# Per-phase schedules of the Vector, Pool and Tensor engines rewritten as tables of named steps, with some steps moved

A Trainium2 kernel in raw Bass, reviewed for correctness before it was run.

## The reference

~~~python
import numpy as np
import jax
import jax.numpy as jnp
def _softmax(x, axis=-1):
    return jax.nn.softmax(x, axis=axis)
def _gelu(x):
    return jax.nn.gelu(x, approximate=True)
def _silu(x):
    return jax.nn.silu(x)
def _sigmoid(x):
    return jax.nn.sigmoid(x)
def _layernorm(x, axis=-1, eps=1e-05):
    m = jnp.mean(x, axis=axis, keepdims=True)
    v = jnp.var(x, axis=axis, keepdims=True)
    return (x - m) / jnp.sqrt(v + eps)
def _scatter_add(tgt, idx, src, axis=0):
    return tgt.at[idx].add(src)
def _segment_sum(src, seg, n):
    return jax.ops.segment_sum(src, seg, n)
kernel_name = 'mk_sandwich_d1_jaxref_r8_8b7ca4'
def setup_inputs(seed: int=0):
    np.random.seed(seed)
    _w = jnp.asarray
    def _L0_attn_setup():
        import jax, jax.numpy as jnp
        import numpy as np
        GROUP_SIZE = 64
        NUM_HEADS = 16
        NUM_KV_HEADS = 4
        ROPE_BASE = 10000.0
        def rms_norm(x):
            eps = jnp.asarray(jnp.finfo(x.dtype).eps, x.dtype)
            return x * jax.lax.rsqrt(jnp.mean(x * x, axis=-1, keepdims=True) + eps)
        def ternary_weight(w, g=GROUP_SIZE):
            wb = w.astype(jnp.bfloat16)
            wg = wb.reshape(-1, g)
            scale = jnp.clip(jnp.mean(jnp.abs(wg), axis=-1, keepdims=True), 1e-08)
            q = jnp.clip(jnp.round(wg / scale), -1, 1)
            wq = (q * scale).reshape(w.shape)
            return wb + jax.lax.stop_gradient(wq - wb)
        def ternary_linear(x, w):
            wt = ternary_weight(w).astype(x.dtype)
            return x @ wt.T
        def apply_rotary_emb(x, cos, sin):
            half = x.shape[-1] // 2
            x1, x2 = (x[..., :half], x[..., half:])
            return jnp.concatenate((x1 * cos + x2 * sin, x1 * -sin + x2 * cos), axis=-1)
        def rotary_tables(seq_len, head_dim, dtype):
            inv_freq = 1.0 / ROPE_BASE ** (jnp.arange(0, head_dim, 2, dtype=jnp.float32) / head_dim)
            freqs = jnp.outer(jnp.arange(seq_len, dtype=jnp.float32), inv_freq)
            cos = jnp.cos(freqs)[None, :, None, :].astype(dtype)
            sin = jnp.sin(freqs)[None, :, None, :].astype(dtype)
            return (cos, sin)
        key = jax.random.key(seed)
        k1, k2, k3 = jax.random.split(key, 3)
        dim = 128
        q_size = NUM_HEADS * (dim // NUM_HEADS)
        kv_size = NUM_KV_HEADS * (dim // NUM_HEADS)
        return {'x': jax.random.normal(k1, (2, 256, dim), dtype=jnp.float32), 'w_qkv': jax.random.normal(k2, (q_size + 2 * kv_size, dim), dtype=jnp.float32) * 0.02, 'w_proj': jax.random.normal(k3, (dim, dim), dtype=jnp.float32) * 0.02, 'q_gain': jnp.ones((NUM_HEADS,), dtype=jnp.float32)}
    _L0_attn_in = _L0_attn_setup()
    def _L0_ffn_setup():
        import jax, jax.numpy as jnp
        import numpy as np
        E = 8
        D = 128
        F = 512
        S, B = (256, 2)
        LN_EPS = 1e-05
        def _moe_forward(input_features, centroids, ln_g, ln_b, W1, b1, W2, b2):
            s, b, d = input_features.shape
            x = jnp.swapaxes(input_features, 0, 1).reshape(-1, d)
            logits = x.astype(jnp.float32) @ centroids.astype(jnp.float32).T
            assign = jnp.argmax(logits, axis=-1)
            onehot = jax.nn.one_hot(assign, E, dtype=x.dtype)
            disp = jnp.einsum('te,td->etd', onehot, x)
            mu = disp.mean(-1, keepdims=True)
            var = disp.var(-1, keepdims=True)
            xn = (disp - mu) * jax.lax.rsqrt(var + LN_EPS)
            xn = xn * ln_g[:, None, :] + ln_b[:, None, :]
            h = jax.nn.relu(jnp.einsum('etd,edf->etf', xn, W1) + b1[:, None, :])
            y = jnp.einsum('etf,efd->etd', h, W2) + b2[:, None, :]
            y = disp + y
            out = jnp.einsum('te,etd->td', onehot, y)
            return jnp.swapaxes(out.reshape(b, s, d), 0, 1)
        key = jax.random.key(seed)
        ks = jax.random.split(key, 8)
        scale_in = 1.0 / np.sqrt(D)
        scale_ff = 1.0 / np.sqrt(F)
        return {'input_features': jax.random.normal(ks[0], (S, B, D), dtype=jnp.float32), 'centroids': jax.random.normal(ks[1], (E, D), dtype=jnp.float32) * scale_in, 'ln_g': jnp.ones((E, D), dtype=jnp.float32), 'ln_b': jnp.zeros((E, D), dtype=jnp.float32), 'W1': jax.random.normal(ks[2], (E, D, F), dtype=jnp.float32) * scale_in, 'b1': jax.random.normal(ks[3], (E, F), dtype=jnp.float32) * 0.01, 'W2': jax.random.normal(ks[4], (E, F, D), dtype=jnp.float32) * scale_ff, 'b2': jax.random.normal(ks[5], (E, D), dtype=jnp.float32) * 0.01}
    _L0_ffn_in = _L0_ffn_setup()
    _d = {'L0_attn_x': _L0_attn_in['x'], 'L0_attn_w_qkv': _L0_attn_in['w_qkv'], 'L0_attn_w_proj': _L0_attn_in['w_proj'], 'L0_attn_q_gain': _L0_attn_in['q_gain'], 'L0_ffn_centroids': _L0_ffn_in['centroids'], 'L0_ffn_ln_g': _L0_ffn_in['ln_g'], 'L0_ffn_ln_b': _L0_ffn_in['ln_b'], 'L0_ffn_W1': _L0_ffn_in['W1'], 'L0_ffn_b1': _L0_ffn_in['b1'], 'L0_ffn_W2': _L0_ffn_in['W2'], 'L0_ffn_b2': _L0_ffn_in['b2']}
    _x0 = _d['L0_attn_x']
    _d['L0_attn_x'] = jax.random.normal(jax.random.fold_in(jax.random.key(seed), 1), (8, 512, 128), dtype=_x0.dtype)
    del _x0
    return _d
def reference(L0_attn_x, L0_attn_w_qkv, L0_attn_w_proj, L0_attn_q_gain, L0_ffn_centroids, L0_ffn_ln_g, L0_ffn_ln_b, L0_ffn_W1, L0_ffn_b1, L0_ffn_W2, L0_ffn_b2):
    def _L0_attn_ref(x, w_qkv, w_proj, q_gain):
        import jax, jax.numpy as jnp
        import numpy as np
        GROUP_SIZE = 64
        NUM_HEADS = 16
        NUM_KV_HEADS = 4
        ROPE_BASE = 10000.0
        def rms_norm(x):
            eps = jnp.asarray(jnp.finfo(x.dtype).eps, x.dtype)
            return x * jax.lax.rsqrt(jnp.mean(x * x, axis=-1, keepdims=True) + eps)
        def ternary_weight(w, g=GROUP_SIZE):
            wb = w.astype(jnp.bfloat16)
            wg = wb.reshape(-1, g)
            scale = jnp.clip(jnp.mean(jnp.abs(wg), axis=-1, keepdims=True), 1e-08)
            q = jnp.clip(jnp.round(wg / scale), -1, 1)
            wq = (q * scale).reshape(w.shape)
            return wb + jax.lax.stop_gradient(wq - wb)
        def ternary_linear(x, w):
            wt = ternary_weight(w).astype(x.dtype)
            return x @ wt.T
        def apply_rotary_emb(x, cos, sin):
            half = x.shape[-1] // 2
            x1, x2 = (x[..., :half], x[..., half:])
            return jnp.concatenate((x1 * cos + x2 * sin, x1 * -sin + x2 * cos), axis=-1)
        def rotary_tables(seq_len, head_dim, dtype):
            inv_freq = 1.0 / ROPE_BASE ** (jnp.arange(0, head_dim, 2, dtype=jnp.float32) / head_dim)
            freqs = jnp.outer(jnp.arange(seq_len, dtype=jnp.float32), inv_freq)
            cos = jnp.cos(freqs)[None, :, None, :].astype(dtype)
            sin = jnp.sin(freqs)[None, :, None, :].astype(dtype)
            return (cos, sin)
        bsz, seqlen, dim = x.shape
        head_dim = dim // NUM_HEADS
        q_size = NUM_HEADS * head_dim
        kv_size = NUM_KV_HEADS * head_dim
        qkv = ternary_linear(x, w_qkv)
        q = qkv[..., :q_size].reshape(bsz, seqlen, NUM_HEADS, head_dim)
        k = qkv[..., q_size:q_size + kv_size].reshape(bsz, seqlen, NUM_KV_HEADS, head_dim)
        v = qkv[..., q_size + kv_size:].reshape(bsz, seqlen, NUM_KV_HEADS, head_dim)
        q, k = (rms_norm(q), rms_norm(k))
        cos, sin = rotary_tables(seqlen, head_dim, q.dtype)
        q = apply_rotary_emb(q, cos, sin)
        k = apply_rotary_emb(k, cos, sin)
        q = q * q_gain.astype(q.dtype)[None, None, :, None]
        rep = NUM_HEADS // NUM_KV_HEADS
        kr = jnp.repeat(k, rep, axis=2)
        vr = jnp.repeat(v, rep, axis=2)
        scale = 1.0 / jnp.sqrt(jnp.asarray(head_dim, q.dtype))
        scores = jnp.einsum('bqhd,bkhd->bhqk', q, kr) * scale
        causal = jnp.tril(jnp.ones((seqlen, seqlen), dtype=bool))
        scores = jnp.where(causal[None, None], scores, jnp.asarray(-jnp.inf, scores.dtype))
        probs = jax.nn.softmax(scores, axis=-1)
        y = jnp.einsum('bhqk,bkhd->bqhd', probs, vr).reshape(bsz, seqlen, dim)
        return ternary_linear(rms_norm(y), w_proj)
    def _L0_ffn_ref(input_features, centroids, ln_g, ln_b, W1, b1, W2, b2):
        import jax, jax.numpy as jnp
        import numpy as np
        E = 8
        D = 128
        F = 512
        S, B = (256, 2)
        LN_EPS = 1e-05
        def _moe_forward(input_features, centroids, ln_g, ln_b, W1, b1, W2, b2):
            s, b, d = input_features.shape
            x = jnp.swapaxes(input_features, 0, 1).reshape(-1, d)
            logits = x.astype(jnp.float32) @ centroids.astype(jnp.float32).T
            assign = jnp.argmax(logits, axis=-1)
            onehot = jax.nn.one_hot(assign, E, dtype=x.dtype)
            disp = jnp.einsum('te,td->etd', onehot, x)
            mu = disp.mean(-1, keepdims=True)
            var = disp.var(-1, keepdims=True)
            xn = (disp - mu) * jax.lax.rsqrt(var + LN_EPS)
            xn = xn * ln_g[:, None, :] + ln_b[:, None, :]
            h = jax.nn.relu(jnp.einsum('etd,edf->etf', xn, W1) + b1[:, None, :])
            y = jnp.einsum('etf,efd->etd', h, W2) + b2[:, None, :]
            y = disp + y
            out = jnp.einsum('te,etd->td', onehot, y)
            return jnp.swapaxes(out.reshape(b, s, d), 0, 1)
        return _moe_forward(input_features, centroids, ln_g, ln_b, W1, b1, W2, b2)
    x = L0_attn_x
    x = x + _layernorm(_L0_attn_ref(_layernorm(x, axis=-1), L0_attn_w_qkv, L0_attn_w_proj, L0_attn_q_gain), axis=-1)
    x = x + _layernorm(_L0_ffn_ref(_layernorm(x, axis=-1), L0_ffn_centroids, L0_ffn_ln_g, L0_ffn_ln_b, L0_ffn_W1, L0_ffn_b1, L0_ffn_W2, L0_ffn_b2), axis=-1)
    return x
_drawn_inputs = setup_inputs
def setup_inputs(seed=0):
    import zlib
    import numpy as np
    out = dict(_drawn_inputs(seed))
    spreads = {'L0_attn_q_gain': (1.0, 0.2), 'L0_ffn_ln_g': (1.0, 0.2), 'L0_ffn_ln_b': (0.0, 0.329)}
    factors = {'L0_ffn_b1': 23.153, 'L0_ffn_b2': 8.0}
    for name, (base, spread) in spreads.items():
        noise = np.random.default_rng([zlib.crc32(name.encode()), seed]).standard_normal(out[name].shape)
        drawn = base * np.exp(spread * noise) if base else spread * noise
        out[name] = jnp.asarray(drawn.astype(out[name].dtype))
    for name, factor in factors.items():
        out[name] = (out[name] * factor).astype(out[name].dtype)
    return out
~~~

## The kernel before

This version passed the check below.

Parts that the change does not touch are left out, as marked.

~~~python
import concourse.bass as bass
from concourse import mybir
from contextlib import ExitStack
F32 = mybir.dt.float32
BF16 = mybir.dt.bfloat16
I32 = mybir.dt.int32
U32 = mybir.dt.uint32
ALU = mybir.AluOpType
ACT = mybir.ActivationFunctionType
AX = mybir.AxisListType
P = 128
BATCHES, SEQ, DIM = 8, 512, 128
HEADS, KV, HD = 16, 4, 8
REP = HEADS // KV
TB = SEQ // P
TILES = BATCHES * TB
QK = (HEADS + KV) * HD
QKV = QK + KV * HD
GROUP = 64
EXPERTS, FF = 8, 512
FB = FF // P
LN_EPS = 1e-5
RMS_EPS = 1.1920928955078125e-07
RSQRT_MAGIC = 0x5F3759DF
SCALE_MIN = 1.0011717677116394e-08
PARTS = 3
Q_PART = [0, 1, 2, 0, 1, 0]
K_PART = [0, 0, 0, 1, 1, 2]
SHIFT_ROW = HD * len(Q_PART)
KROWS = 96
GAIN_BOUND = 8.0
SCORES = 1280
SEG = [0, 512, 1024, 896]
DIAG = [(0, 512, 3), (896, 0, 1)]
ROW_X, ROW_U, ROW_R, ROW_ID, ROW = 0, DIM, 2 * DIM, 2 * DIM + 1, 2 * DIM + 2
TOKENS = BATCHES * SEQ
CAP = TOKENS + P
SORTED = TOKENS // P + EXPERTS - 1
STEP = 3
STEPS = SORTED // STEP
NO_TOKEN = 1 << 20
T_ID, T_TRI, T_COS, T_SIN = 0, 128, 256, 256 + TB * QK
T_PREF = T_SIN + TB * QK
T_BASE = T_PREF + EXPERTS
T_S = T_BASE + EXPERTS
T_ALL = T_S + SORTED
DRAINED_BY = {"Y2": "dve", "P0": "act", "P1": "dve", "P2": "dve", "Y3": "dve", "O0": "act", "O1": "act",
              "Y0": "dve", "P3": "dve", "P4": "dve", "O2": "act", "Y1": "dve", "O3": "dve", "O4": "dve"}
AT_HEAD = {-1: ["P0"], 0: ["Y2"], 1: ["P1"], 2: ["P2"], 4: ["Y3"], 6: ["O0"], 7: ["O1"], 8: ["Y0"],
           11: ["P3"], 12: ["P4", "Y1"], 13: ["O2"], 14: ["O3"], 15: ["O4"]}
FULL = [s for h in sorted(AT_HEAD) for s in AT_HEAD[h]]
PRO, FIRST, LOOP, LAST, END = range(5)
ORDER = {PRO: [s for s in FULL if s[0] == "P"],
         FIRST: [s for s in FULL if s[0] == "P" or s in ("Y0", "Y1")],
         LOOP: FULL,
         LAST: [s for s in FULL if s[0] != "P"],
         END: [s for s in FULL if s[0] == "O" or s in ("Y2", "Y3")]}
LOOPS = BATCHES - 2
MIXED = {PRO: 1, FIRST: 1, LOOP: LOOPS, LAST: 1, END: 1}
def base(per_phase, phase, i):
    done = sum(per_phase[p] * MIXED[p] for p in range(phase))
    return done + per_phase[phase] * (i - 1) if phase == LOOP else done
def counts(of):
    return {p: sum(1 for s in ORDER[p] if of(s)) for p in ORDER}
MISC = counts(lambda s: True)
BY = {e: counts(lambda s, e=e: DRAINED_BY[s] == e) for e in ("dve", "act")}
HEADS_IN = {PRO: 0, FIRST: HEADS, LOOP: HEADS, LAST: HEADS, END: 0}
PV_IN = {PRO: 0, FIRST: KV - 1, LOOP: KV, LAST: KV, END: 1}
YT_IN = {PRO: 0, FIRST: 2, LOOP: 4, LAST: 4, END: 2}
POST_IN = {PRO: 0, FIRST: 0, LOOP: 1, LAST: 1, END: 1}
PREP_IN = {PRO: 1, FIRST: 1, LOOP: 1, LAST: 0, END: 0}
# ... lines 72 to 83 left out
def sandwich(nc, x, w_qkv, w_proj, q_gain, centroids, ln_g, ln_b, W1, b1, W2, b2, tables, out):
    rows = nc.dram_tensor("rows_by_expert", [EXPERTS * CAP, ROW], F32).ap()
    out_rows = out.rearrange("b s d -> (b s) d")
    ctx = ExitStack()
    with ctx:
        def sb(name, shape, dt=F32):
            return ctx.enter_context(nc.sbuf_tensor(name, shape, dt))
        def sem(name):
            return ctx.enter_context(nc.semaphore(name))
# ... lines 93 to 99 left out
        PAD = TILES + TB
        x_all = sb("x_all", [P, PAD, DIM])
        tok_all = sb("tok_all", [P, TILES], I32)
        row_out = sb("row_out", [P, TB, ROW])
        w1 = sb("w1", [P, EXPERTS * FF])
# ... lines 105 to 162 left out
        NWB = 5
# ... lines 164 to 210 left out
        ps = ctx.enter_context(nc.psum_tensor("ps", [P, 4096], F32))
        BANK = 512
# ... lines 213 to 341 left out
        YT_ORDER = {PRO: [], FIRST: [0, 1], LOOP: [2, 3, 0, 1], LAST: [2, 3, 0, 1], END: [2, 3]}
# ... lines 343 to 348 left out
        def _(sp):
# ... lines 350 to 354 left out
            sp.dma_start(w_raw3[:, 3:5, :], wp_v).then_inc(loaded_w, 16)
            sp.dma_start(x_all[:, 0:TB, :], x_v[:, 0:TB, :]).then_inc(loaded_x, 16)
            sp.dma_start(table[:], tables).then_inc(loaded_t, 16)
            sp.dma_start(x_all[:, TB:2 * TB, :], x_v[:, TB:2 * TB, :]).then_inc(loaded_t, 16)
# ... lines 359 to 362 left out
            sp.dma_start(rows8[:, 3, :], b1.rearrange("e (f p) -> (e f) p", p=P)).then_inc(loaded_t, 16)
            sp.dma_start(x_all[:, 2 * TB:TILES, :], x_v[:, 2 * TB:, :]).then_inc(loaded_moe, 16)
            sp.dma_start(w1[:].rearrange("p (e f) -> p e f", e=EXPERTS),
                         W1.rearrange("e d f -> d e f")).then_inc(loaded_moe, 16)
# ... lines 367 to 371 left out
            def move(phase, i, half):
# ... lines 373 to 379 left out
                if phase == LOOP:
                    sp.wait_ge(scores_ready, base(HEADS_IN, phase, i))
                for step, q_parts in (("P3", (0, 1)), ("P4", (2,))):
                    e, v = drained_after(phase, i, step)
# ... lines 384 to 393 left out
            for e in range(EXPERTS):
                first = sp.value_load(fill_i[0:1, e:e + 1], min_val=0, max_val=EXPERTS * CAP - P)
                sp.dma_start(rows[bass.ds(first, P), :], fill[:]).then_inc(filled, 16)
            sp.wait_ge(filled, 16 * EXPERTS)
            sp.wait_ge(scattered, 16 * TILES)
            sorted_loads(sp)
        def sorted_pool(pool):
# ... lines 401 to 441 left out
        def _(pool):
# ... lines 443 to 465 left out
            def body(phase, i, half):
                if phase == LOOP:
                    pool.sem_clear(step_pool)
                    done[0] = 0
                prep, post = PREP_IN[phase], POST_IN[phase]
                p_now = base(PREP_IN, phase, i) + 1
                o_now = base(POST_IN, phase, i) + 1
                def x_stats(n, lo, hi):
                    hold(pool, x_var, n)
                    rsqrt(x_rstd[:, lo:hi], x_mv[:, lo:hi, 1], 1.0, LN_EPS, hi - lo, x_rstd_ready)
                def mask(h):
                    n = base(HEADS_IN, phase, i) + h + 1
                    hold(pool, exp_done, n)
                    for first, step, blocks in DIAG:
                        a = probs[:, h % (2 * REP), first:first + P]
                        v = bass.AP(a.tensor, a.offset, [a.ap[0], [step, blocks], [1, P]])
                        nc.gpsimd.affine_select(out=v, in_=v, compare_op=ALU.is_ge, fill=0.0, base=0,
                                                pattern=[[0, blocks], [1, P]], channel_multiplier=-1
                                                ).then_inc(masked, 1)
                def square_qk():
                    hold(pool, qk_copied, p_now)
                    nc.gpsimd.tensor_tensor(sq[:], qk, qk, ALU.mult).then_inc(qk_sq, 1)
                def square_y():
                    hold(pool, yn_ready, o_now)
                    yv = yn[:].rearrange("p t h d -> p t (h d)")
                    nc.gpsimd.tensor_tensor(ysq[:], yv, yv, ALU.mult).then_inc(ysq_ready, 1)
                def rstd_z():
                    hold(pool, y_ms_ready, o_now)
                    link(nc.gpsimd.tensor_scalar(y_ms[:], y_ms[:], LN_EPS / DIM, LN_EPS * RMS_EPS,
                                                 ALU.mult, ALU.add))
                    settle()
                    hold(pool, z_var, o_now)
                    link(nc.gpsimd.tensor_tensor(z_rstd[:], y_ms[:], z_mv[:, :, 1], ALU.add))
                    settle()
                    nc.gpsimd.tensor_tensor(z_rstd[:], z_rstd[:], minus_half[:, 0:TB], ALU.pow
                                            ).then_inc(z_rstd_ready, 1)
                def rstd_x2():
                    hold(pool, x2_var, o_now)
                    rsqrt(x2_rstd[:], x2_mv[:, :, 1], 1.0, LN_EPS, TB, x2_rstd_ready)
                    hold(pool, x2_rstd_ready, o_now)
                    link(nc.gpsimd.tensor_tensor(u_var[:], x2_rstd[:], x2_rstd[:], ALU.mult))
                    settle()
                    link(nc.gpsimd.tensor_tensor(u_var[:], u_var[:], x2_mv[:, :, 1], ALU.mult))
                    settle()
                    rsqrt(u_var[:], u_var[:], 1.0, LN_EPS, TB, u_rstd_ready)
                def scatter():
                    hold(pool, slot_ready, o_now)
                    for t in range(TB):
                        nc.gpsimd.indirect_dma_start(
                            out=rows, out_offset=bass.IndirectOffsetOnAxis(ap=slot[:, t:t + 1], axis=0),
                            in_=row_out[:, t, :], in_offset=None).then_inc(scattered, 16)
                if phase == PRO:
                    x_stats(1, 0, 2 * TB)
                heads = range(HEADS) if HEADS_IN[phase] else []
                side = {3: [square_qk] * prep, 5: [square_y] * post, 9: [rstd_z] * post,
                        12: [rstd_x2] * post, 15: [scatter] * post}
                if phase == FIRST:
                    side[13] = [lambda: x_stats(2, 2 * TB, TILES)]
                for h in range(HEADS):
                    if h in heads:
                        mask(h)
                    for f in side.get(h, []):
                        f()
            iterations(pool, body)
            sorted_pool(pool)
        def sorted_act(act):
            act.wait_ge(plan_ready, 1)
            def body(s):
                ex = experts_of(act, s)
                for t in range(STEP):
                    act.wait_ge(h_ps_ready, s.n * STEP + t + 1)
                    if not s.starts(2):
                        act.wait_ge(y_ps_ready, (s.n - 2) * STEP + t + 1)
                    for f in range(FB):
                        o = (2 + t) * BANK + f * P
                        nc.scalar.activation(hid[:, s.at + t, f * P:(f + 1) * P], ps[:, o:o + P], ACT.Relu,
                                             bias=b1_t[:, bass.ds(ex[t] * FB + f, 1)]).then_inc(hid_ready, 1)
            each_step(act, body)
        @block.scalar
        def _(act):
            def body(phase, i, half):
                def copy_y(g):
                    n = base(YT_IN, phase, i) + YT_ORDER[phase].index(g) + 1
                    act.wait_ge(pv_done, n)
                    if not (isinstance(n, int) and n == 1):
                        act.wait_ge(misc_ready, prev_y(phase, i, g))
                    nc.scalar.copy(yt[:], y_ps).then_inc(yt_copied, 1)
                def exp(h):
                    n = base(HEADS_IN, phase, i) + h
                    act.wait_ge(scores_ready, n + 1)
                    if h % REP == 0 and not (phase == FIRST and h < 2 * REP):
                        act.wait_ge(pv_done, (i * KV + h // REP) - 1)
                    s0 = (h % 2) * 3 * BANK
                    nc.scalar.activation(probs[:, h % (2 * REP), :], ps[:, s0:s0 + SCORES], ACT.Exp
                                         ).then_inc(exp_done, 1)
                def drain(step, dst):
# ... lines 562 to 566 left out
                for h in range(-1, HEADS):
                    if h >= 0 and h % REP == 0:
                        g = (h // REP - 2) % KV
                        if g in YT_ORDER[phase]:
                            copy_y(g)
                    if h >= 0 and HEADS_IN[phase]:
                        exp(h)
                    for step in AT_HEAD.get(h, []):
                        if DRAINED_BY[step] == "act" and step in ORDER[phase]:
                            drain(step, copies[step])
            iterations(act, body)
# ... lines 578 to 614 left out
        def _(pe):
# ... lines 616 to 624 left out
            BLOCKS = REP * TB
            def guard(phase, i, half):
# ... lines 627 to 629 left out
                with pe.Fori(0, KV) as g:
                    for r in range(REP):
                        for t in range(TB):
# ... lines 633 to 635 left out
                            nc.tensor.matmul(ps[:, t * BANK:t * BANK + P * (t + 1)],
                                             q_block.rearrange("p a s -> p (a s)"),
                                             keys.rearrange("p a s -> p (a s)"),
                                             start=True, stop=True).then_inc(guard_scores, 1)
                hold(pe, guard_parts, i + 1)
                for t in range(TB):
# ... lines 642 to 645 left out
            def body(phase, i, half):
# ... lines 647 to 668 left out
                def values(g, j):
# ... lines 670 to 673 left out
                    if j == 0:
                        pe.wait_ge(masked, 2 * REP * (n + 1))
                        if not (isinstance(n, int) and n == 0):
                            pe.wait_ge(yt_copied, n)
# ... lines 678 to 694 left out
                def p_step(k):
# ... lines 696 to 703 left out
                    elif k in (1, 2):
                        if k == 1:
                            emptied("P0")
                            if phase == PRO:
                                pe.wait_ge(wt_copied, 1)
                        for t in range(2):
                            tt = 2 * (k - 1) + t
                            last = nc.tensor.matmul(m[:, t * QKV:(t + 1) * QKV], xnt[:, tt * P:(tt + 1) * P],
                                                    wt_qkv[:], start=True, stop=True)
                    else:
                        if k == 3:
                            pe.wait_ge(parts_ready, n)
                        mb = m.bitcast(BF16)
                        for c in range(2 if k == 3 else 1):
                            for t in range(TB):
                                o = (c * TB + t) * P
                                last = nc.tensor.transpose(mb[:, o:o + P], parts[:, c if k == 3 else 2, t, 0:P],
                                                           ident_b[:])
                        if k == 4:
# ... lines 723 to 727 left out
                def o_step(k):
# ... lines 729 to 737 left out
                    elif k == 1:
                        emptied("O0")
                        for t in range(TB):
                            last = nc.tensor.matmul(m[:, t * P:(t + 1) * P], ynt[:, t * P:(t + 1) * P],
                                                    wt_proj[:], start=True, stop=True)
                    elif k == 2:
                        pe.wait_ge(u_ready, n)
                        for t in range(TB):
                            last = nc.tensor.transpose(m[:, t * P:(t + 1) * P],
                                                       row_out[:, t, ROW_U:ROW_U + DIM], ident)
                    elif k == 3:
                        emptied("O2")
                        for t in range(TB):
                            last = nc.tensor.matmul(m[:, t * EXPERTS:(t + 1) * EXPERTS],
                                                    xnt[:, t * P:(t + 1) * P], cent_t[:], start=True, stop=True)
                    else:
                        pe.wait_ge(onehot_ready, n)
                        for t in range(TB + 1):
                            o = m[:, t * EXPERTS:(t + 1) * EXPERTS]
                            for b in range(t):
                                last = nc.tensor.matmul(o, ones_b[:], onehot[:, b, :], start=(b == 0),
                                                        stop=(b == TB - 1))
                            if t < TB:
                                last = nc.tensor.matmul(o, tri_b[:], onehot[:, t, :], start=(t == 0), stop=True)
                    last.then_inc(misc_ready, 1)
                segs = {1: [0, 1], 2: [2, 3]}
                if HEADS_IN[phase]:
                    with pe.If(big == 1):
                        guard(phase, i, half)
                for h in range(-1, HEADS):
                    if HEADS_IN[phase] and h >= 0:
                        scores(h)
                    for step in AT_HEAD.get(h, []):
                        if step in ORDER[phase]:
                            {"Y": y_turn, "P": p_step, "O": o_step}[step[0]](int(step[1]))
                    g = h // REP - 1
                    if (phase in (LOOP, LAST)) or (phase == FIRST and g >= 0) or (phase == END and g < 0):
                        for j in segs.get(h % REP, []) if h >= 0 else []:
                            values(g, j)
            iterations(pe, body)
            sorted_pe(pe)
        def make_plan(dve, link, settle):
            V = nc.vector
            one = table[0:1, :]
            bases = one[:, T_BASE:T_BASE + EXPERTS]
            link(V.tensor_tensor(n_tok[0:1, :], region[0:1, :], bases, ALU.subtract))
            link(V.tensor_copy(fill_i[:], region[0:1, :]))
            settle()
            link(V.tensor_scalar(n_tiles[:], n_tok[0:1, :], float(P - 1), None, ALU.add))
            settle()
            link(V.tensor_copy(n_int[:], n_tiles[:]))
            settle()
            link(V.tensor_scalar(n_int[:], n_int[:], 7, None, ALU.arith_shift_right))
            settle()
            link(V.tensor_copy(n_tiles[:], n_int[:]))
            settle()
            link(V.memset(plan_ones, 1.0))
            settle()
            link(V.tensor_tensor_scan(end_t[:], plan_ones, n_tiles[:], 0.0, ALU.mult, ALU.add))
            settle()
            start_t = plan_start
# ... lines 799 to 807 left out
            number = plan_number
            link(V.tensor_reduce(number, past[:, :, 1:EXPERTS], AX.X, ALU.add))
            local = plan_local
            full = [1, SORTED, EXPERTS]
# ... lines 812 to 818 left out
            settle()
            link(V.tensor_tensor(local, local, bases.unsqueeze(1).to_broadcast(full), ALU.add))
            mine = plan_mine
            link(V.tensor_tensor(mine, past[:, :, 0:EXPERTS], past[:, :, 1:EXPERTS + 1], ALU.subtract))
            settle()
            link(V.tensor_tensor(local, local, mine, ALU.mult))
            settle()
            first = plan_first
            link(V.tensor_reduce(first, local, AX.X, ALU.add))
            settle()
            V.tensor_copy(starts_i[:].unsqueeze(2), first).then_inc(plan_ready, 1)
        def sorted_dve(dve):
            V = nc.vector
# ... lines 832 to 840 left out
            def affine(s):
                ex = experts_of(dve, s)
                dve.wait_ge(sxt_ps_ready, (s.n + 1) * STEP)
                for t in range(STEP):
# ... lines 845 to 847 left out
                    V.tensor_scalar(sxt[:, s.at + t, :], ps[:, o:o + P], g_t[:, bass.ds(ex[t], 1)],
                                    bb_t[:, bass.ds(ex[t], 1)], ALU.mult, ALU.add).then_inc(sxt_ready, 1)
            def sums(s):
                dve.wait_ge(y_ps_ready, (s.n + 1) * STEP)
# ... lines 852 to 867 left out
            def results(s):
# ... lines 869 to 872 left out
                for t in range(STEP):
# ... lines 874 to 876 left out
                    V.tensor_tensor(res[:, s.at + t, :].unsqueeze(1), y_s[:, s.at + t, :].unsqueeze(1),
                                    srt[:, bass.ds(s.n * STEP + t, 1), 0:DIM], ALU.add).then_inc(res_ready, 1)
            def body(s):
                if not is_last(s):
# ... lines 881 to 893 left out
        def _(dve):
            V = nc.vector
# ... lines 896 to 971 left out
            def guard(phase, i, half):
# ... lines 973 to 998 left out
                hold(dve, guard_turned, i + 1)
                if phase != FIRST:
                    hold(dve, guard_loaded, 16 * i)
                V.tensor_copy(g_turned[:], ps.bitcast(BF16)[0:PARTS * HEADS, 0:SEQ]).then_inc(guard_copied, 1)
                hold(dve, guard_copied, i + 1)
            def body(phase, i, half):
                if phase == LOOP:
                    dve.sem_clear(step_dve)
                    done[0] = 0
                prep, post = PREP_IN[phase], POST_IN[phase]
                p_now = base(PREP_IN, phase, i) + 1
                o_now = base(POST_IN, phase, i) + 1
                def ready(step):
                    dve.wait_ge(misc_ready, misc_value(phase, i, step))
                def emptied(step):
                    e, v = drained_after(phase, i, step)
                    dve.wait_ge(drained[e], v)
                def x_stats(lo, hi):
                    for t in range(lo, hi):
                        link(V.bn_stats(stats[:, t, :], x_all[:, t, :]))
# ... lines 1019 to 1022 left out
                    V.memset(zstat[:, 0, 0:1], 0.0).then_inc(x_var, 1)
                def norm_x(batch, first=False):
                    if phase == FIRST:
                        dve.wait_ge(loaded_moe, 64)
                        x_stats(2 * TB, TILES)
                        dve.wait_ge(x_rstd_ready, 2)
                    if not first:
                        dve.wait_ge(misc_ready, misc_value(phase, i, "P0"))
                    for t in range(TB):
# ... lines 1032 to 1035 left out
                        if t < TB - 1:
                            link(ins)
                    ins.then_inc(xn_ready, 1)
                def drain_y(g):
                    ready(f"Y{g}")
                    src = misc_ps.rearrange("p (t h c) -> p t h c", t=TB, h=REP)[:, :, :, 0:HD + 1]
                    V.tensor_copy(ya[:, :, g * REP:(g + 1) * REP, :], src).then_inc(drained["dve"], 1)
                def drain_qkv(k):
                    step = f"P{k}"
                    ready(step)
                    V.tensor_copy(qkv[:, 2 * (k - 1):2 * k, :],
                                  misc_ps[:, 0:2 * QKV].rearrange("p (t c) -> p t c", t=2)
                                  ).then_inc(drained["dve"], 1)
                def place_v():
                    if phase >= LOOP:
                        dve.wait_ge(pv_done, i * KV)
                    link(V.tensor_copy(v_op[:, 1 - half, :, :, 0:HD],
                                       qkv[:, :, QK:QKV].rearrange("p t (g d) -> p t g d", g=KV)))
                def after_qkv():
                    settle()
                    emptied("P2")
                    V.memset(zstat[:, 0, 0:1], 0.0).then_inc(qk_copied, 1)
                    H = HEADS * HD // 2
                    K = KV * HD // 2
                    sin3 = sin.rearrange("p (t c) -> p t c", t=TB)
                    for a, b, n in ((0, H, H), (H, 0, H), (P, P + K, K), (P + K, P, K)):
                        link(V.tensor_tensor(swp[:, :, a:a + n], qk[:, :, b:b + n], sin3[:, :, a:a + n], ALU.mult))
                def sum_squares():
                    dve.wait_ge(qk_sq, p_now)
                    link(V.tensor_reduce(ss[:, :, 0:HEADS], sq[:, :, 0:P].rearrange("p t (d h) -> p t h d", h=HEADS),
                                         AX.X, ALU.add))
                    link(V.tensor_reduce(ss[:, :, HEADS:], sq[:, :, P:QK].rearrange("p t (d g) -> p t g d", g=KV),
                                         AX.X, ALU.add))
                    settle()
                    link(V.tensor_tensor(qk, qk, cos.rearrange("p (t c) -> p t c", t=TB), ALU.mult))
                    settle()
                    link(V.tensor_scalar(ss[:], ss[:], 1.0 / HD, RMS_EPS, ALU.mult, ALU.add))
                    link(V.tensor_tensor(qk, qk, swp[:], ALU.add))
                def first_root():
                    settle()
                    link(V.tensor_scalar(rs[:].bitcast(I32), ss[:].bitcast(I32), 1, None,
                                         ALU.logical_shift_right))
                    settle()
                    link(V.tensor_scalar(rs[:].bitcast(I32), rs[:].bitcast(I32), -1, RSQRT_MAGIC,
                                         ALU.mult, ALU.add))
                def newton(n):
                    for _ in range(n):
                        settle()
                        link(V.scalar_tensor_tensor(rs_t[:], rs[:], -0.5, ss[:], ALU.mult, ALU.mult))
                        settle()
                        link(V.tensor_tensor(rs_t[:], rs_t[:], rs[:], ALU.mult))
                        settle()
                        link(V.scalar_tensor_tensor(rs[:], rs_t[:], 1.5, rs[:], ALU.add, ALU.mult))
                def scale_qk():
                    settle()
                    link(V.tensor_tensor(rs[:, :, 0:HEADS], rs[:, :, 0:HEADS],
                                         gain[:].unsqueeze(1).to_broadcast([P, TB, HEADS]), ALU.mult))
                    settle()
                    for t in range(TB):
                        link(V.tensor_tensor(qk[:, t, 0:P].rearrange("p (d h) -> p d h", h=HEADS),
                                             qk[:, t, 0:P].rearrange("p (d h) -> p d h", h=HEADS),
                                             rs[:, t, 0:HEADS].unsqueeze(1).to_broadcast([P, HD, HEADS]), ALU.mult))
                        link(V.tensor_tensor(qk[:, t, P:QK].rearrange("p (d g) -> p d g", g=KV),
                                             qk[:, t, P:QK].rearrange("p (d g) -> p d g", g=KV),
                                             rs[:, t, HEADS:].unsqueeze(1).to_broadcast([P, HD, KV]), ALU.mult))
                def split_parts():
                    settle()
                    if phase != PRO:
                        dve.wait_ge(misc_ready, base(MISC, phase, i))
                    link(V.tensor_copy(parts[:, 0], qk))
                    settle()
                    link(V.tensor_tensor(qk, qk, parts[:, 0], ALU.subtract))
                def split_rest():
                    settle()
                    link(V.tensor_copy(parts[:, 1], qk))
# ... lines 1111 to 1113 left out
                    V.tensor_copy(k_parts[:].rearrange("p t c k -> p c t k"), parts[:, :, :, P:QK]
                                  ).then_inc(parts_ready, 1)
                def drain_parts(k):
                    step = f"P{k}"
                    ready(step)
                    if phase != PRO and k == 3:
                        dve.wait_ge(ops_loaded, (i + 1) * 16 * 2 * len(Q_PART))
                    src = misc_ps.bitcast(BF16)
                    if k == 3:
                        V.tensor_copy(qt[:, 0:2, :], src.rearrange("p (c s) -> p c s", c=2)
                                      ).then_inc(drained["dve"], 1)
                    else:
                        link(V.tensor_copy(qt[:, 2, :], src[:, 0:SEQ]))
                        V.tensor_copy(kt[:], src[0:KROWS, SEQ:2 * SEQ]).then_inc(drained["dve"], 1)
                def norm_y():
                    emptied("Y3")
                    link(V.reciprocal(y_rl[:], ya[:, :, :, HD]))
                    settle()
                    V.tensor_tensor(yn[:].rearrange("p t h d -> p (t h) d"),
                                    ya[:, :, :, 0:HD].rearrange("p t h d -> p (t h) d"),
                                    y_rl[:].rearrange("p t h -> p (t h)").unsqueeze(2)
                                    .to_broadcast([P, TB * HEADS, HD]), ALU.mult).then_inc(yn_ready, 1)
                def mean_y():
                    dve.wait_ge(ysq_ready, o_now)
                    V.tensor_reduce(y_ms[:], ysq[:], AX.X, ALU.add).then_inc(y_ms_ready, 1)
                def ln_stats(src, mv, signal):
                    for t in range(TB):
# ... lines 1141 to 1148 left out
                def rows_of(t, lo, hi):
                    return row_out[:, t, lo:hi]
                def stats_z():
                    emptied("O1")
                    ln_stats(lambda t: z[:, t, :], z_mv, z_var)
                def residual():
                    dve.wait_ge(z_rstd_ready, o_now)
                    for t in range(TB):
                        link(V.tensor_scalar(z[:, t, :], z[:, t, :], z_mv[:, t, 0:1], z_rstd[:, t:t + 1],
                                             ALU.subtract, ALU.mult))
                    settle()
                    if not (isinstance(o_now, int) and o_now == 1):
                        dve.wait_ge(scattered, 16 * TB * (o_now - 1))
                    link(V.tensor_tensor(row_out[:, :, 0:DIM], x_all[:, bass.ds((i - 1) * TB, TB), :], z[:],
                                         ALU.add))
                    settle()
                    dve.sem_inc(z_used, 1)
                    link(V.tensor_copy(row_out[:, :, ROW_ID:ROW].bitcast(I32),
                                       tok_all[:, bass.ds((i - 1) * TB, TB)].unsqueeze(2)))
                    settle()
                    ln_stats(lambda t: rows_of(t, 0, DIM), x2_mv, x2_var)
                def make_u():
                    dve.wait_ge(x2_rstd_ready, o_now)
                    for t in range(TB):
# ... lines 1173 to 1176 left out
                    ins.then_inc(u_ready, 1)
                def choose():
                    ready("O3")
                    lg = misc_ps[:, 0:TB * EXPERTS].rearrange("p (t e) -> p t e", t=TB)
# ... lines 1181 to 1190 left out
                    V.tensor_tensor(onehot[:], lg_eq[:], lg_max[:].unsqueeze(2).to_broadcast([P, TB, EXPERTS]),
                                    ALU.is_equal).then_inc(onehot_ready, 1)
                def place():
                    ready("O4")
                    m = misc_ps
                    link(V.tensor_tensor(slot8[:], m[:, 0:TB * EXPERTS].rearrange("p (t e) -> p t e", t=TB),
                                         region[:].unsqueeze(1).to_broadcast([P, TB, EXPERTS]), ALU.add))
                    settle()
                    V.tensor_tensor(region[:], region[:], m[:, TB * EXPERTS:(TB + 1) * EXPERTS],
                                    ALU.add).then_inc(drained["dve"], 1)
                    link(V.tensor_tensor(slot8[:], slot8[:], onehot[:], ALU.mult))
                    settle()
                    link(V.tensor_reduce(slot_f[:], slot8[:], AX.X, ALU.add))
                    dve.wait_ge(u_rstd_ready, o_now)
                    link(V.tensor_copy(row_out[:, :, ROW_R:ROW_R + 1], u_var[:].unsqueeze(2)))
                    settle()
                    V.tensor_copy(slot[:], slot_f[:]).then_inc(slot_ready, 1)
                    dve.wait_ge(drained["dve"], base(BY["dve"], phase, i) + BY["dve"][phase])
                    hold(dve, slot_ready, o_now)
                ends = FIRST <= phase <= LAST
                if phase == PRO:
                    dve.wait_ge(loaded_x, 16)
                    x_stats(0, 2 * TB)
                    dve.wait_ge(x_rstd_ready, 1)
                    norm_x(0, first=True)
                ends = FIRST <= phase <= LAST
                turns = [(lambda: drain_y(2), phase >= LOOP),
                         (lambda: drain_qkv(1), prep), (lambda: drain_qkv(2), prep), (after_qkv, prep),
                         (sum_squares, prep), (first_root, prep),
                         (lambda: drain_y(3), phase >= LOOP), (norm_y, post), (place_v, prep),
                         (lambda: newton(3), prep), (scale_qk, prep), (mean_y, post), (stats_z, post),
                         (lambda: drain_y(0), ends),
                         (split_parts, prep), (residual, post), (split_rest, prep), (make_u, post),
                         (lambda: drain_parts(3), prep), (lambda: drain_parts(4), prep),
                         (lambda: norm_x(i + 2), prep), (lambda: drain_y(1), ends),
                         (choose, post), (place, post)]
                if HEADS_IN[phase]:
                    with dve.If(big == 1):
                        guard(phase, i, half)
                for f, on in turns:
                    if on:
                        f()
                if phase in (FIRST, LOOP):
                    settle()
            iterations(dve, body)
            make_plan(dve, link, settle)
            sorted_dve(dve)
def tables_of_shapes():
    import numpy as np
    t = np.zeros((P, T_ALL), np.float32)
    t[:, T_ID:T_ID + P] = np.eye(P)
    t[:, T_TRI:T_TRI + P] = np.triu(np.ones((P, P)), 1)
    inv = (1.0 / np.float32(10000.0) ** (np.arange(0, HD, 2, dtype=np.float32) / np.float32(HD))).astype(np.float32)
    ang = np.outer(np.arange(SEQ, dtype=np.float32), inv).astype(np.float32)
    c, s = np.cos(ang.astype(np.float64)), np.sin(ang.astype(np.float64))
    c = np.concatenate([c, c], 1).astype(np.float32)
    s = np.concatenate([s, -s], 1).astype(np.float32)
    for name, tab in ((T_COS, c), (T_SIN, s)):
        q = np.repeat(tab, HEADS, axis=1)
        k = np.repeat(tab, KV, axis=1)
# ... lines 1251 to 1256 left out
_INS = ["L0_attn_x", "L0_attn_w_qkv", "L0_attn_w_proj", "L0_attn_q_gain", "L0_ffn_centroids", "L0_ffn_ln_g",
        "L0_ffn_ln_b", "L0_ffn_W1", "L0_ffn_b1", "L0_ffn_W2", "L0_ffn_b2"]
def kernel(**inputs):
# ... lines 1260 to 1268 left out
    for name, a in arrays.items():
        args.append(nc.dram_tensor(name, a.shape, _mybir.dt.from_np(a.dtype), kind="ExternalInput").ap())
    args.append(nc.dram_tensor("out", (BATCHES, SEQ, DIM), F32, kind="ExternalOutput").ap())
# ... lines 1272 to 1275 left out
~~~

## The change

The change lifts the per-head schedule out of the engine bodies into module-level tables: `PV_AT` for the value matmuls, `POOL_AT` for Pool's side work and `DVE_ORDER` for the Vector engine. The Pool and Vector bodies each build a dictionary of the steps active in the phase and walk their table. The Pool steps `square_qk`, `rstd_z` and `rstd_x2` move one head earlier. On the Vector engine `sum_squares` and `first_root` move behind `norm_y` and `place_v`, and the Newton steps are split so that `mean_y` sits between them.

~~~diff
--- before.py
+++ after.py
@@ -47,8 +47,14 @@
 DRAINED_BY = {"Y2": "dve", "P0": "act", "P1": "dve", "P2": "dve", "Y3": "dve", "O0": "act", "O1": "act",
               "Y0": "dve", "P3": "dve", "P4": "dve", "O2": "act", "Y1": "dve", "O3": "dve", "O4": "dve"}
 AT_HEAD = {-1: ["P0"], 0: ["Y2"], 1: ["P1"], 2: ["P2"], 4: ["Y3"], 6: ["O0"], 7: ["O1"], 8: ["Y0"],
            11: ["P3"], 12: ["P4", "Y1"], 13: ["O2"], 14: ["O3"], 15: ["O4"]}
+PV_AT = {1: [0, 1], 2: [2, 3]}
+POOL_AT = {2: ["square_qk"], 5: ["square_y"], 8: ["rstd_z"], 11: ["rstd_x2"], 15: ["scatter"]}
+DVE_ORDER = ["drain_y2", "drain_qkv1", "drain_qkv2", "rotate", "drain_y3", "norm_y", "place_v",
+             "sum_squares", "first_root", "newton1", "mean_y", "newton2", "newton3", "scale_qk", "stats_z",
+             "drain_y0", "split_parts", "residual", "split_rest", "make_u", "drain_parts3",
+             "drain_parts4", "norm_x", "drain_y1", "choose", "place"]
 FULL = [s for h in sorted(AT_HEAD) for s in AT_HEAD[h]]
 PRO, FIRST, LOOP, LAST, END = range(5)
 ORDER = {PRO: [s for s in FULL if s[0] == "P"],
          FIRST: [s for s in FULL if s[0] == "P" or s in ("Y0", "Y1")],
@@ -515,18 +521,21 @@
                             out=rows, out_offset=bass.IndirectOffsetOnAxis(ap=slot[:, t:t + 1], axis=0),
                             in_=row_out[:, t, :], in_offset=None).then_inc(scattered, 16)
                 if phase == PRO:
                     x_stats(1, 0, 2 * TB)
-                heads = range(HEADS) if HEADS_IN[phase] else []
-                side = {3: [square_qk] * prep, 5: [square_y] * post, 9: [rstd_z] * post,
-                        12: [rstd_x2] * post, 15: [scatter] * post}
-                if phase == FIRST:
-                    side[13] = [lambda: x_stats(2, 2 * TB, TILES)]
-                for h in range(HEADS):
-                    if h in heads:
+                steps = {}
+                if prep:
+                    steps["square_qk"] = square_qk
+                if post:
+                    steps.update({"square_y": square_y, "rstd_z": rstd_z, "rstd_x2": rstd_x2, "scatter": scatter})
+                for h in range(-1, HEADS):
+                    if h >= 0 and HEADS_IN[phase]:
                         mask(h)
-                    for f in side.get(h, []):
-                        f()
+                    if phase == FIRST and h == HEADS - 3:
+                        x_stats(2, 2 * TB, TILES)
+                    for step in POOL_AT.get(h, []):
+                        if step in steps:
+                            steps[step]()
             iterations(pool, body)
             sorted_pool(pool)
         def sorted_act(act):
             act.wait_ge(plan_ready, 1)
@@ -759,9 +768,8 @@
                                                         stop=(b == TB - 1))
                             if t < TB:
                                 last = nc.tensor.matmul(o, tri_b[:], onehot[:, t, :], start=(t == 0), stop=True)
                     last.then_inc(misc_ready, 1)
-                segs = {1: [0, 1], 2: [2, 3]}
                 if HEADS_IN[phase]:
                     with pe.If(big == 1):
                         guard(phase, i, half)
                 for h in range(-1, HEADS):
@@ -771,9 +779,9 @@
                         if step in ORDER[phase]:
                             {"Y": y_turn, "P": p_step, "O": o_step}[step[0]](int(step[1]))
                     g = h // REP - 1
                     if (phase in (LOOP, LAST)) or (phase == FIRST and g >= 0) or (phase == END and g < 0):
-                        for j in segs.get(h % REP, []) if h >= 0 else []:
+                        for j in PV_AT.get(h % REP, []) if h >= 0 else []:
                             values(g, j)
             iterations(pe, body)
             sorted_pe(pe)
         def make_plan(dve, link, settle):
@@ -1050,9 +1058,9 @@
                     if phase >= LOOP:
                         dve.wait_ge(pv_done, i * KV)
                     link(V.tensor_copy(v_op[:, 1 - half, :, :, 0:HD],
                                        qkv[:, :, QK:QKV].rearrange("p t (g d) -> p t g d", g=KV)))
-                def after_qkv():
+                def rotate():
                     settle()
                     emptied("P2")
                     V.memset(zstat[:, 0, 0:1], 0.0).then_inc(qk_copied, 1)
                     H = HEADS * HD // 2
@@ -1077,16 +1085,15 @@
                                          ALU.logical_shift_right))
                     settle()
                     link(V.tensor_scalar(rs[:].bitcast(I32), rs[:].bitcast(I32), -1, RSQRT_MAGIC,
                                          ALU.mult, ALU.add))
-                def newton(n):
-                    for _ in range(n):
-                        settle()
-                        link(V.scalar_tensor_tensor(rs_t[:], rs[:], -0.5, ss[:], ALU.mult, ALU.mult))
-                        settle()
-                        link(V.tensor_tensor(rs_t[:], rs_t[:], rs[:], ALU.mult))
-                        settle()
-                        link(V.scalar_tensor_tensor(rs[:], rs_t[:], 1.5, rs[:], ALU.add, ALU.mult))
+                def newton():
+                    settle()
+                    link(V.scalar_tensor_tensor(rs_t[:], rs[:], -0.5, ss[:], ALU.mult, ALU.mult))
+                    settle()
+                    link(V.tensor_tensor(rs_t[:], rs_t[:], rs[:], ALU.mult))
+                    settle()
+                    link(V.scalar_tensor_tensor(rs[:], rs_t[:], 1.5, rs[:], ALU.add, ALU.mult))
                 def scale_qk():
                     settle()
                     link(V.tensor_tensor(rs[:, :, 0:HEADS], rs[:, :, 0:HEADS],
                                          gain[:].unsqueeze(1).to_broadcast([P, TB, HEADS]), ALU.mult))
@@ -1206,31 +1213,29 @@
                     settle()
                     V.tensor_copy(slot[:], slot_f[:]).then_inc(slot_ready, 1)
                     dve.wait_ge(drained["dve"], base(BY["dve"], phase, i) + BY["dve"][phase])
                     hold(dve, slot_ready, o_now)
-                ends = FIRST <= phase <= LAST
-                if phase == PRO:
-                    dve.wait_ge(loaded_x, 16)
-                    x_stats(0, 2 * TB)
-                    dve.wait_ge(x_rstd_ready, 1)
-                    norm_x(0, first=True)
-                ends = FIRST <= phase <= LAST
-                turns = [(lambda: drain_y(2), phase >= LOOP),
-                         (lambda: drain_qkv(1), prep), (lambda: drain_qkv(2), prep), (after_qkv, prep),
-                         (sum_squares, prep), (first_root, prep),
-                         (lambda: drain_y(3), phase >= LOOP), (norm_y, post), (place_v, prep),
-                         (lambda: newton(3), prep), (scale_qk, prep), (mean_y, post), (stats_z, post),
-                         (lambda: drain_y(0), ends),
-                         (split_parts, prep), (residual, post), (split_rest, prep), (make_u, post),
-                         (lambda: drain_parts(3), prep), (lambda: drain_parts(4), prep),
-                         (lambda: norm_x(i + 2), prep), (lambda: drain_y(1), ends),
-                         (choose, post), (place, post)]
+                steps = {}
+                if phase >= LOOP:
+                    steps.update({"drain_y2": lambda: drain_y(2), "drain_y3": lambda: drain_y(3)})
+                if FIRST <= phase <= LAST:
+                    steps.update({"drain_y0": lambda: drain_y(0), "drain_y1": lambda: drain_y(1)})
+                if prep:
+                    steps.update({"drain_qkv1": lambda: drain_qkv(1), "drain_qkv2": lambda: drain_qkv(2),
+                                  "rotate": rotate, "sum_squares": sum_squares, "first_root": first_root,
+                                  "newton1": newton, "newton2": newton, "newton3": newton,
+                                  "scale_qk": scale_qk, "split_parts": split_parts, "split_rest": split_rest,
+                                  "place_v": place_v, "drain_parts3": lambda: drain_parts(3),
+                                  "drain_parts4": lambda: drain_parts(4), "norm_x": lambda: norm_x(i + 2)})
+                if post:
+                    steps.update({"norm_y": norm_y, "mean_y": mean_y, "stats_z": stats_z, "residual": residual,
+                                  "make_u": make_u, "choose": choose, "place": place})
                 if HEADS_IN[phase]:
                     with dve.If(big == 1):
                         guard(phase, i, half)
-                for f, on in turns:
-                    if on:
-                        f()
+                for step in DVE_ORDER:
+                    if step in steps:
+                        steps[step]()
                 if phase in (FIRST, LOOP):
                     settle()
             iterations(dve, body)
             make_plan(dve, link, settle)
~~~

## The check

The check is the build for the chip, then a run in the instruction-level simulator with its race detector on. The run must end, and the outputs must be finite and agree with the reference within bounds. The ways it can end:

A. it passes
B. a data race: two accesses to the same memory (SBUF, PSUM or DRAM) that nothing orders, a PSUM bank conflict among them
C. a semaphore race: a wait that different increments can meet, or an increment or clear that is not ordered with a wait and can change what the wait sees
D. deadlock or hang: instructions wait on each other for ever, whether the build finds the cycle, the simulator stops, or the run times out
E. NaN or inf turns up in an output or on the way
F. wrong values: finite, but they differ from the reference by more than the check allows
G. a read of memory that was never written or still holds another tile's data, or an access out of bounds
H. the build refuses the kernel: no space, an operand or instruction that the hardware rules do not allow, or a check of the builder such as low-precision accumulation
I. the chip stops the program with an error

## The review, before the run

**Start-up in phase PRO (least trust).** The old Vector body opened PRO with `dve.wait_ge(loaded_x, 16)`, `x_stats(0, 2 * TB)`, `dve.wait_ge(x_rstd_ready, 1)` and `norm_x(0, first=True)`. The diff removes all four along with `turns`. The new `steps` dictionary has no entry for them, and no other hunk touches the Vector body's entry. The only `norm_x` left is `lambda: norm_x(i + 2)`, which in PRO is batch 1.

Semaphore counts for what remains:
- `x_var`: Vector's `x_stats` increments it once per call. Before, there were two calls, one in PRO and one inside `norm_x` when `phase == FIRST`. Now there is one, in FIRST. Pool still calls `x_stats(1, 0, 2 * TB)` in PRO, with `hold(pool, x_var, 1)`, and `x_stats(2, ...)` in FIRST. Supply is 1 and demand is 2.
- `xn_ready`: the first increment came from `norm_x(0, first=True)`. Tensor's `P0` transposes `xn`. Its wait is in lines not shown, but the passing version must have waited for `xn_ready >= 1` there.
- The surviving PRO `norm_x` takes the non-first path and waits for `misc_value(phase, i, "P0")`. So `P0` needs `xn_ready`, and the only remaining producer needs `P0`.
- Vector does not even reach that line. Its first PRO step is `drain_qkv1`, which does `ready("P1")`, and `P1` follows `P0` on Tensor.

Trip by trip in PRO:
- Pool holds at `x_var >= 1`.
- Tensor waits at `P0`.
- Scalar waits to drain `P0`.
- Vector waits for `P1`.
- Nothing in flight can raise any of these; the DMA loads only raise their own `loaded_*` semaphores.

Even if `P0` did not wait, Vector's `dve.wait_ge(x_rstd_ready, 2)` in FIRST needs Pool's second statistics pass. That pass needs `x_var >= 2`, which never comes. The stall does not depend on the hidden line.

**Reordered Vector steps.**
- `sum_squares` waits for `qk_sq`. Pool supplies it at head 2, after `rotate` raises `qk_copied`. No cycle.
- `place_v` reads only columns `QK:QKV`, while `sum_squares` rewrites `qk`. These are disjoint.
- `rotate` still signals `qk_copied` before the `swp` products. The later `qk * cos` still follows the `qk_sq` wait, so Pool's read of `qk` is ordered.
- Each `newton` starts with `settle()`. `mean_y` between two of them touches only `ysq` and `y_ms`. Three calls remain, so the numerics are unchanged.

**Pool placement.**
- `rstd_z` at head 8 needs `mean_y` and `stats_z`, the latter through `O1` at head 7. Neither needs a mask beyond head 8.
- `rstd_x2` at head 11 needs `residual`, which follows `drain_y0`. `Y0` is at head 8 and its values need masks 0 to 3. No cycle.
- `square_y` and `scatter` keep heads 5 and 15. FIRST's statistics keep `HEADS - 3`, which is 13.

**Tensor.** `PV_AT` equals the old `segs`, guarded by the same `h >= 0`. The PV order and the `yt_copied` waits do not change.

**Phase gating.** Apart from the start-up block, each named step has the condition it had in `turns`: drains of `Y2` and `Y3` from LOOP on, `Y0` and `Y1` from FIRST to LAST, the rest by `prep` or `post`. All 26 names in `DVE_ORDER` match dictionary keys.

**Build, space, values.** No new buffers, shapes or operand forms appear, so refusal by the operand rules is unlikely. An uninitialised read of `xn` or `x_rstd` would require passing waits that are never met. Wrong values would require the run to end.

Chances: A 2%, B 1%, C 2%, D 91%, E 0.5%, F 0.5%, G 2%, H 1%, I 0%.
Forecast: D

## The result

The version deadlocked.

~~~text
DeadlockException: Deadlock detected!
simulate(): machine quiescent with 26 timeline(s) still parked — deadlock:
  core 0 I-1123: parked on SemWait { wait: SyncWait { sync_type: semaphore, id: 122, ant_name: Some("x_var"), wait_mode: sem_ge_imm, wait_value: Some(1), wait_reg: None }, receive_overhead_ns: 8 }
  core 0 I-2378: parked on SemWait { wait: SyncWait { sync_type: semaphore, id: 118, ant_name: Some("misc_ready"), wait_mode: sem_ge_imm, wait_value: Some(1), wait_reg: None }, receive_overhead_ns: 8 }
  core 0 I-2380: parked on DeviceAcquire { device: Engine { engine: Activation, component: WAIT_STAGE }, role: OTHER, parts: DeviceParts { mask: 65535, mode: 0 } }
  core 0 I-2382: parked on DeviceAcquire { device: Engine { engine: Activation, component: WAIT_STAGE }, role: OTHER, parts: DeviceParts { mask: 65535, mode: 0 } }
  core 0 I-2384: parked on DeviceAcquire { device: Engine { engine: Activation, component: WAIT_STAGE }, role: OTHER, parts: DeviceParts { mask: 65535, mode: 0 } }
  core 0 I-2386: parked on DeviceAcquire { device: Engine { engine: Activation, component: WAIT_STAGE }, role: OTHER, parts: DeviceParts { mask: 65535, mode: 0 } }
  core 0 I-2388: parked on DeviceAcquire { device: Engine { engine: Activation, component: WAIT_STAGE }, role: OTHER, parts: DeviceParts { mask: 65535, mode: 0 } }
  core 0 I-2390: parked on DeviceAcquire { device: Engine { engine: Activation, component: WAIT_STAGE }, role: OTHER, parts: DeviceParts { mask: 65535, mode: 0 } }
  core 0 I-2392: parked on DeviceAcquire { device: Engine { engine: Activation, component: WAIT_STAGE }, role: OTHER, parts: DeviceParts { mask: 65535, mode: 0 } }
  core 0 I-2394: parked on DeviceAcquire { device: Engine { engine: Activation, component: WAIT_STAGE }, role: OTHER, parts: DeviceParts { mask: 65535, mode: 0 } }
  core 0 I-3434: parked on DeviceAcquire { device: Engine { engine: PE, component: WAIT_STAGE }, role: OTHER, parts: DeviceParts { mask: 65535, mode: 0 } }
  core 0 I-3434: parked on SemWait { wait: SyncWait { sync_type: semaphore, id: 121, ant_name: Some("xn_ready"), wait_mode: sem_ge_imm, wait_value: Some(1), wait_reg: None }, receive_overhead_ns: 29 }
  core 0 I-3435: parked on DeviceAcquire { device: Engine { engine: PE, component: WAIT_STAGE }, role: OTHER, parts: DeviceParts { mask: 65535, mode: 0 } }
  core 0 I-3436: parked on DeviceAcquire { device: Engine { engine: PE, component: WAIT_STAGE }, role: OTHER, parts: DeviceParts { mask: 65535, mode: 0 } }
  core 0 I-3437
~~~

## The repair

A later version passed the same check. Against the failing version:

~~~diff
--- before.py
+++ after.py
@@ -1208,18 +1208,23 @@
                     link(V.tensor_tensor(slot8[:], slot8[:], onehot[:], ALU.mult))
                     settle()
                     link(V.tensor_reduce(slot_f[:], slot8[:], AX.X, ALU.add))
                     dve.wait_ge(u_rstd_ready, o_now)
                     link(V.tensor_copy(row_out[:, :, ROW_R:ROW_R + 1], u_var[:].unsqueeze(2)))
                     settle()
                     V.tensor_copy(slot[:], slot_f[:]).then_inc(slot_ready, 1)
                     dve.wait_ge(drained["dve"], base(BY["dve"], phase, i) + BY["dve"][phase])
                     hold(dve, slot_ready, o_now)
+                if phase == PRO:
+                    dve.wait_ge(loaded_x, 16)
+                    x_stats(0, 2 * TB)
+                    dve.wait_ge(x_rstd_ready, 1)
+                    norm_x(0, first=True)
                 steps = {}
                 if phase >= LOOP:
                     steps.update({"drain_y2": lambda: drain_y(2), "drain_y3": lambda: drain_y(3)})
                 if FIRST <= phase <= LAST:
                     steps.update({"drain_y0": lambda: drain_y(0), "drain_y1": lambda: drain_y(1)})
                 if prep:
                     steps.update({"drain_qkv1": lambda: drain_qkv(1), "drain_qkv2": lambda: drain_qkv(2),
                                   "rotate": rotate, "sum_squares": sum_squares, "first_root": first_root,
                                   "newton1": newton, "newton2": newton, "newton3": newton,
~~~

## Why

**The fault.** The change rewrites the end of the Vector engine's `body`. Along with `turns` it deletes the start-up block of phase PRO:

`dve.wait_ge(loaded_x, 16)`, `x_stats(0, 2 * TB)`, `dve.wait_ge(x_rstd_ready, 1)`, `norm_x(0, first=True)`.

The new `steps` dictionary has no entry that does this work. Its only `norm_x` is `lambda: norm_x(i + 2)`.

**Code order and the waits.**

1. In Pool's body, PRO begins with `x_stats(1, 0, 2 * TB)`, whose first line is `hold(pool, x_var, n)` with `n` = 1. The increment of `x_var` is the `V.memset(...).then_inc(x_var, 1)` at the end of Vector's `x_stats`. The deleted block called that in PRO, ahead of every turn. After the change the only call is inside `norm_x` under `if phase == FIRST:`, which comes in Vector's program after all of PRO's steps. Pool therefore waits for an increment that Vector would issue only a phase later. The message shows this as `x_var` with `wait_value: Some(1)`.

2. Tensor's first PRO step is `P0`, at head -1. It waits for `xn_ready`, which `norm_x` raises in its last line. The deleted `norm_x(0, first=True)` stood before `P0`'s need and skipped the `misc_ready` wait. The surviving PRO call takes `if not first:` and waits for `misc_value(phase, i, "P0")`, so it comes after `P0`. The message shows `xn_ready` with `wait_value: Some(1)` on PE.

3. Scalar drains `P0`, so it waits for the first `misc_ready`, which Tensor would raise at the end of `P0` (those lines are left out). The message shows `misc_ready` with `wait_value: Some(1)`, with later Activation instructions parked on the wait stage.

4. Vector's first active PRO step is `drain_qkv1`, which runs `ready("P1")`. `P1` follows `P0` in Tensor's program, so Vector waits for Tensor, and Tensor for a later step of Vector's. That closes the cycle.

The printed message breaks off at `I-3437`, so Vector's own entry is not seen. Point 4 rests on the code.

A second shortage lies behind the first. `x_var` now receives one increment in all, while Pool asks for 1 in PRO and 2 in FIRST. Vector's `dve.wait_ge(x_rstd_ready, 2)` in FIRST depends on Pool's second pass. Supplying `xn_ready` alone would therefore not be enough (not run): Pool would still stand at its first hold on `x_var` in PRO, so Vector would stop in `sum_squares`, which waits for Pool's `qk_sq`, before it reached FIRST.

**The repair.** It puts back one block of five lines under `if phase == PRO:`, before `steps` is filled:
- `x_stats(0, 2 * TB)` supplies the first `x_var`, so Pool can compute `x_rstd`, and the total becomes 2 against 2.
- `dve.wait_ge(x_rstd_ready, 1)` orders Vector's use of `x_rstd` after Pool's result.
- `norm_x(0, first=True)` makes the first batch's `xn` and raises `xn_ready` to 1, which frees `P0` and then `misc_ready`.
- `dve.wait_ge(loaded_x, 16)` does not break the cycle. It keeps the statistics from reading `x_all` before the first load lands.

This is a cure, not a silencing: the missing work is done again, and the later version passed the whole check, values included.

**What has nothing to do with it.** The repair leaves `PV_AT`, `POOL_AT`, `DVE_ORDER`, the split of `newton` and the earlier Pool steps as they were, and that version passed. The duplicate `ends = FIRST <= phase <= LAST` that was also deleted is not needed, since the new code tests the phase directly.

**Not settled.** The definitions of `hold` and `misc_value` are left out, so the exact value Vector waited for in `ready("P1")` is not shown. No run restored only part of the block.

## On a chip

Yes: the code never issues the increments that Pool and Tensor wait for, so the engines would stop in phase PRO and the execution would end in a timeout. This rests on the code and on the Trainium skill's page "Debugging Trainium Hangs", which names unsatisfiable semaphore waits as a cause of kernel hangs; no chip run is shown.

## The review in hindsight

The review was right in letter and cause. The deciding step was to read the removed lines as work and not only as scheduling: "The diff removes all four along with `turns`. The new `steps` dictionary has no entry for them". It then counted `x_var` at "Supply is 1 and demand is 2" and saw that the surviving `norm_x` in PRO needs `P0`, which needs `norm_x`.

The message confirms three of its four predicted waits: Pool on `x_var`, Tensor on `xn_ready`, and Scalar on `misc_ready` for `P0`. The fourth, Vector at `P1`, falls outside the printed part.

It inferred the hidden wait on `xn_ready` from the version that passed, and backed it with a second argument through `x_rstd_ready` that does not need that line. Its clearance of the moved Pool and Vector steps agrees with the repair, which kept them and passed.

## What to carry to other kernels

When a list of steps is rewritten as a table, compare all the deleted lines with the new entries, including one-time start-up code that stood beside the old list. For each semaphore that a deleted line, or a function called there, increments, count increments against waits again over every phase. Check the first trip on its own: a steady-state step that waits for the previous round cannot stand in for the step that starts the pipeline.
